# A change to a kernel

A Trainium2 kernel in raw Bass. Each change is traced through the code before it is run; then its result is given, and at the end why.

## The inputs

From the reference program:

~~~python
kernel_name = 'mk_gnn_resnorm_d2_gnn_r64_12c019'
_drawn_inputs = setup_inputs
def setup_inputs(seed: int=0):
    np.random.seed(seed)
    _w = jnp.asarray
    def _rec_inputs():
        import jax
        import jax.numpy as jnp
        _gk = jax.random.key(seed)
        x = 7.22e-05 + 1 * jax.random.normal(jax.random.fold_in(_gk, 1), (100000, 64), jnp.float32)
        src = jax.random.randint(jax.random.fold_in(_gk, 2), (50000,), 0, 100000, jnp.int32)
        dst = jnp.minimum((100000 * jax.random.uniform(jax.random.fold_in(_gk, 3), (50000,)) ** 2.0).astype(jnp.int32), 99999)
        _o = jnp.argsort(dst, stable=True)
        src = src[_o]
        dst = dst[_o]
        return (x, src, dst)
    x, src, dst = _rec_inputs()
    def _L0_gnn_setup():
        import jax, jax.numpy as jnp
        import numpy as np
        N = 2048
        IN_DIM = 64
        OUT_DIM = 64
        K = 6
        E = N * K
        key = jax.random.key(seed)
        k1, k2, k3, k4 = jax.random.split(key, 4)
        x = jax.random.normal(k1, (N, IN_DIM), dtype=jnp.float32)
        W = jax.random.normal(k2, (2 * IN_DIM, OUT_DIM), dtype=jnp.float32) / np.sqrt(2 * IN_DIM)
        b = jax.random.normal(k3, (OUT_DIM,), dtype=jnp.float32) * 0.01
        tgt = jnp.repeat(jnp.arange(N, dtype=jnp.int32), K)
        src = jax.random.randint(k4, (E,), 0, N, dtype=jnp.int32)
        edge_index = jnp.stack([tgt, src], axis=0)
        return {'x': x, 'W': W, 'b': b, 'edge_index': edge_index}
    _L0_gnn_all = _L0_gnn_setup()
    _L0_gnn_in = {k: v for k, v in _L0_gnn_all.items() if k in ('W', 'b')}
    del _L0_gnn_all
    def _L1_gnn_setup():
        import jax, jax.numpy as jnp
        import numpy as np
        N_NODES = 100000
        N_EDGES = 25000
        N_CHANNELS = 64
        HIDDEN_DIM = 32
        POLY_DEGREE = 5
        DEG_CLAMP = 1000000.0
        key = jax.random.key(seed)
        k1, k2, k3, k4, k5, k6 = jax.random.split(key, 6)
        x = jax.random.normal(k1, (N_NODES, N_CHANNELS), dtype=jnp.float32)
        edge_index = jax.random.randint(k2, (2, N_EDGES), 0, N_NODES, dtype=jnp.int32)
        fan1 = N_CHANNELS + 4
        W1 = jax.random.uniform(k3, (HIDDEN_DIM, fan1), jnp.float32, -1.0, 1.0) / np.sqrt(fan1)
        b1 = jax.random.uniform(k4, (HIDDEN_DIM,), jnp.float32, -1.0, 1.0) / np.sqrt(fan1)
        W2 = jax.random.uniform(k5, (POLY_DEGREE + 1, HIDDEN_DIM), jnp.float32, -1.0, 1.0) / np.sqrt(HIDDEN_DIM)
        b2 = jax.random.uniform(k6, (POLY_DEGREE + 1,), jnp.float32, -1.0, 1.0) / np.sqrt(HIDDEN_DIM)
        return {'x': x, 'edge_index': edge_index, 'W1': W1, 'b1': b1, 'W2': W2, 'b2': b2}
    _L1_gnn_all = _L1_gnn_setup()
    _L1_gnn_in = {k: v for k, v in _L1_gnn_all.items() if k in ('W1', 'b1', 'W2', 'b2')}
    del _L1_gnn_all
    return {'x': x, 'src': src, 'dst': dst, 'L0_gnn_W': _L0_gnn_in['W'], 'L0_gnn_b': _L0_gnn_in['b'], 'L1_gnn_W1': _L1_gnn_in['W1'], 'L1_gnn_b1': _L1_gnn_in['b1'], 'L1_gnn_W2': _L1_gnn_in['W2'], 'L1_gnn_b2': _L1_gnn_in['b2']}
def setup_inputs(seed=0):
    import zlib
    import numpy as np
    out = dict(_drawn_inputs(seed))
    spreads = {}
    factors = {'L0_gnn_b': 8.0}
    for name, (base, spread) in spreads.items():
        noise = np.random.default_rng([zlib.crc32(name.encode()), seed]).standard_normal(out[name].shape)
        drawn = base * np.exp(spread * noise) if base else spread * noise
        out[name] = jnp.asarray(drawn.astype(out[name].dtype))
    for name, factor in factors.items():
        out[name] = (out[name] * factor).astype(out[name].dtype)
    return out
~~~

## The kernel

This version passes the check below. Parts that the changes do not touch are left out, as marked.

~~~python
from contextlib import ExitStack, contextmanager
import concourse.bass as bass
from concourse import mybir
FP32, FP16, BF16 = mybir.dt.float32, mybir.dt.float16, mybir.dt.bfloat16
I32, U32, U8 = mybir.dt.int32, mybir.dt.uint32, mybir.dt.uint8
ALU = mybir.AluOpType
ACT = mybir.ActivationFunctionType
AX = mybir.AxisListType
ds = bass.ds
P = 128
N = 100000
C = 64
# ... lines 13 to 24 left out
ET = 392
EB = ET // 4
QB = 50
GT = 4
GPOS = GT * P
NG = 100
NT = NG * GT
NPOS = NG * GPOS
# ... lines 33 to 44 left out
ROUNDS = 49
TAIL_W = (NPOS + P - ROUNDS * 1024) * 3 * C // P
SPLIT = (0, 112, NP)
EARLY_D = 138
D_GT = 3
GATHERS = 220
LATE = 1
def bc(ap, n):
    return ap.unsqueeze(2).to_broadcast([ap.shape[0], ap.shape[1], n])
@contextmanager
def semaphores(nc):
    held = []
    def sem(name):
        held.append(nc.alloc_semaphore(name))
        return held[-1]
    yield sem
    nc.clear_and_free_semaphores(held)
    nc.all_engine_barrier()
class Names:
    pass
class Chain:
    def __init__(self, eng, sem):
        self.eng, self.sem, self.n = eng, sem, 0
    def __call__(self, instruction):
        instruction.then_inc(self.sem, 1)
# ... lines 70 to 75 stand in the diff
    return values
def node_dma(eng, sem, dst, src):
    for a, b in zip(SPLIT, SPLIT[1:]):
        eng.dma_start(dst(a, b), src(a, b)).then_inc(sem, 16)
def build(nc, x, src, dst, W0, b0, W1, b1, W2, b2, out):
    def dram(name, shape, dt):
        return nc.dram_tensor(name, shape, dt).ap()
    d = Names()
    d.x, d.src, d.dst, d.out = x, src, dst, out
    d.W0, d.b0, d.W1, d.b1, d.W2, d.b2 = W0, b0, W1, b1, W2, b2
    d.src_rows = dram("src_rows", [ET * P], FP32)
    d.hi_rows = dram("hi_rows", [ET * P], FP32)
    d.dst_hi_rows = dram("dst_hi_rows", [ET * P], FP32)
    d.rec = dram("rec", [REC, EXT], FP32)
    d.x_ext = dram("x_ext", [N + 1, EXTW], FP32)
    d.factor = dram("factor", [N, 1], FP32)
    d.tab = [dram("tab0", [NPOS + P, 2 * C], FP32), dram("tab1", [NPOS + P, 3 * C], FP32)]
    d.own = dram("own", [NPOS + P, 2 * C], FP32)
    with ExitStack() as keep:
        def sb(name, shape, dt=FP32):
            return keep.enter_context(nc.sbuf_tensor(name, shape, dt))
        k = Names()
        k.ident, k.upper, k.ones = sb("ident", [P, P]), sb("upper", [P, P]), sb("ones", [P, P])
        k.iota = sb("iota", [P, NR], FP16)
        k.D, k.spare = sb("D", [NP, NC]), [sb("last", [P, NC]), sb("idle", [P, NC])]
        k.last, k.idle = (t[0:NP, :] for t in k.spare)
# ... lines 102 to 105 left out
        with nc.sbuf_tensor("cont", [C, NPOS + 16], U8) as cont, ExitStack() as scope:
# ... lines 107 to 109 left out
            k.to, k.nd = sb("to", [P, NT], U32), sb("nd_rec", [P, NT, 4])
            k.Ds = sb("Ds", [P, NT])
            k.mean2, k.M2n = sb("mean2", [NP, NC]), sb("M2n", [NP, NC])
            with ExitStack() as mixed:
# ... lines 114 to 116 left out
                with ExitStack() as summed:
                    k.sums_ps = summed.enter_context(nc.psum_tensor("sums", [KN, BANK], FP32))
                    k.M2, k.total = (summed.enter_context(nc.sbuf_tensor(nm, [P, NG + 1, NST], FP32)) for nm in ("M2", "total"))
# ... lines 120 to 126 left out
            with (nc.sbuf_tensor("ahead", [P, ROUNDS * 4 * HT * C], FP32) as k.ahead,
                  nc.sbuf_tensor("late_to", [P, 4 * HT], U32) as k.late_to):
                sum_pass(nc, d, k, "H1", 1, gather=d.tab[1], chunks=(56, NCH), late=ROUNDS - LATE)
                results(nc, d, k)
def count_and_place(nc, d, k):
    with ExitStack() as scope:
        def sb(name, shape, dt=FP32):
            return scope.enter_context(nc.sbuf_tensor(name, shape, dt))
        sem = scope.enter_context(semaphores(nc))
# ... lines 136 to 153 left out
        x_at = sb("x_at", [P, ET], U32)
# ... lines 155 to 165 left out
        with (nc.sbuf_tensor("ids", [P, 2, BLK, P], I32) as ids,
              nc.sbuf_tensor("id_rows", [P, 2, BLK, P], FP32) as rows,
# ... lines 168 to 207 left out
            def _(dve):
# ... lines 209 to 223 left out
                dve.tensor_scalar(x_at[:, 0:ET], recs[:, 0:ET, 1], 0.0, None, ALU.max)
                dve.tensor_copy(edge_x[:, :, :, C:EXT].rearrange("p b j w -> p (b j) w"), recs[:, 0:ET, :])
# ... lines 226 to 244 left out
                    for b in range(BLK):
                        last = pe.transpose(tr_ps[:, which, b * P:(b + 1) * P], rows[:, which, b, :], k.ident[:])
                    last.then_inc(tr_done, 1)
            @block.sync
            def _(sp):
                sp.wait_ge(ids_blank, 1)
                full = E // P
                for which, v in enumerate((d.src, d.dst)):
                    for b in range(BLK - 1):
                        sp.dma_start(ids[:, which, b, :], v[b * P * P:(b + 1) * P * P].rearrange("(t e) -> t e", e=P)
                                     ).then_inc(ids_ready, 16)
                    t = (BLK - 1) * P
                    sp.dma_start(ids[0:full - t, which, BLK - 1, :], v[t * P:full * P].rearrange("(t e) -> t e", e=P)
                                 ).then_inc(ids_ready, 16)
                    sp.dma_start(ids[full - t:full - t + 1, which, BLK - 1, 0:E - full * P],
                                 v[full * P:E].unsqueeze(0)).then_inc(ids_ready, 16)
                sp.wait_ge(rows_ready, 1)
                for tab, rws in ((d.src_rows, rows[:, 0]), (d.hi_rows, hirow[:, 0]), (d.dst_hi_rows, hirow[:, 1])):
                    for b in range(BLK):
                        n = min(P, ET - b * P)
                        sp.dma_start(tab[b * P * P:(b * P + n) * P].rearrange("(t e) -> t e", e=P), rws[0:n, b, :]
                                     ).then_inc(rows_stored, 16)
                sp.wait_ge(rows_stored, 3 * BLK * 16)
        oh_ready, oh_used, far_done, dst_ready = (
            [sem(f"{nm}{s}") for s in range(2)] for nm in ("oh_ready", "oh_used", "far_done", "dst_ready"))
        zero_ready, counted, cch, fch, ych = sem("zero_ready"), sem("counted"), sem("cch"), sem("fch"), sem("ych")
# ... lines 271 to 277 stand in the diff
            ohd = isb("ohd", [P, 2, 4, NROW], BF16)
            ohc = isb("ohc", [P, 2, 4, 2, NR], BF16)
            far = isb("far", [P, 2, 4, NROW])
            zero = isb("zero", [P, BANK], BF16)
            cps = [inner.enter_context(nc.psum_tensor(f"cps{w}", [NP, 2, BANK], FP32)) for w in range(3)]
            block = inner.enter_context(nc.Block())
            @block.vector
            def _(dve):
                dve.memset(zero[:], 0.0).then_inc(zero_ready, 1)
                with dve.Fori(0, EB // 2) as i:
                    for u in range(2):
                        dve.wait_ge(oh_used[u], i)
                        for j in range(4):
                            t = ds(i * 2 + u + j * EB, 1)
                            dve.tensor_scalar(ohp[:, u, j], k.iota[:, 0:NROW], hi[:, 0, t], None, ALU.is_equal)
                            for w in range(2):
                                last = dve.tensor_scalar(ohc[:, u, j, w], k.iota[:], lo[:, w, t], None, ALU.is_equal)
                            last.then_inc(oh_ready[u], 1)
                link = Chain(dve, cch)
                dve.wait_ge(counted, 1)
                for w in range(3):
                    link(dve.tensor_copy(cnt[:, w].rearrange("p (h c) -> p h c", h=2), cps[w][:, :, 0:NR]))
# ... lines 300 to 310 stand in the diff
                    act.wait_ge(dst_ready[u], i)
                    for j in range(4):
                        last = act.activation(far[:, u, j], k.iota[:, 0:NROW], ACT.Abs, scale=-1.0,
                                              bias=hi[:, 1, ds(i * 2 + u + j * EB, 1)])
                    last.then_inc(far_done[u], 1)
                    act.wait_ge(far_done[u], i + 1)
                    act.wait_ge(oh_used[u], i)
                    act.activation(ohd[:, u], far[:, u], ACT.Relu, bias=1.0, scale=-1.0).then_inc(dst_ready[u], 1)
                act.wait_ge(init, 3)
                act.dma_start(d.x_ext[N:N + 1, :], x_pad[:]).then_inc(fills, 16)
                for t, width in ((d.tab[0], 2), (d.tab[1], 3), (d.own, 2)):
                    act.dma_start(t[ROUNDS * 1024:, :].rearrange("(p r) f -> p (r f)", p=P),
                                  zeros[:, 0:TAIL_W // 3 * width]).then_inc(fills, 16)
                with act.Fori(0, EB // 2) as i:
                    for s in range(2):
                        dst_rows(i, s)
            @block.sync
            def _(sp):
                parts = d.rec.rearrange("(p a r) f -> p a (r f)", p=P, r=REC_W)
                sp.wait_ge(init, 3)
                with sp.Fori(0, REC // P // REC_W) as c:
                    done, = settle(sp, k, c)
                    sp.wait_ge(dst_ready[0], done)
                    sp.dma_start(parts[:, ds(c, 1), :], rec0[:].rearrange("p r f -> p (r f)").unsqueeze(1)
                                 ).then_inc(rec_filled, 16)
            @block.tensor
            def _(pe):
# ... lines 338 to 341 left out
                with pe.Fori(0, EB // 2) as i:
# ... lines 343 to 358 left out
        with ExitStack() as inner:
            isb = lambda name, shape, dt=FP32: inner.enter_context(nc.sbuf_tensor(name, shape, dt))
# ... lines 361 to 367 left out
            byte, moved, near, flag = (isb(nm, [P, 2, 4]) for nm in ("byte", "moved", "near", "flag"))
# ... lines 369 to 376 left out
            def _(dve):
# ... lines 378 to 385 left out
                def classify(i, s, ahead):
# ... lines 387 to 402 left out
                    dve.tensor_scalar(near[:, s], moved[:, s], 1.0 / 512, ROUND, ALU.add, ALU.add).then_inc(near_ready[s], 1)
                    if ahead:
                        hot_bytes(i + 1, s)
                    dve.wait_ge(near_ready[s], i + 1)
                    dve.scalar_tensor_tensor(flag[:, s], near[:, s], ROUND, moved[:, s], ALU.subtract, ALU.is_gt
                                             ).then_inc(flagged[s], 1)
                    hot(i, s, 3)
                    dve.wait_ge(flagged[s], i + 1)
                    for j in range(4):
                        last = dve.tensor_scalar(ohp[:, s, j], k.iota[:, 0:NROW], hi[:, 0, ds(i * 8 + s * 4 + j, 1)],
                                                 flag[:, s, j:j + 1], ALU.is_equal, ALU.mult)
                    last.then_inc(weighted[s], 1)
                dve.memset(zero[:], 0.0).then_inc(zero_ready, 1)
                link(dve.tensor_tensor(both[:], cnt[:, 0], cnt[:, 1], ALU.add))
                link(dve.tensor_scalar(flags, both[:], 0.0, None, ALU.is_gt))
                link(dve.tensor_tensor(flags.rearrange("p (q b) -> p q b", b=8), flags.rearrange("p (q b) -> p q b", b=8),
                                       bit_weight[:].unsqueeze(1).to_broadcast([NP, 2 * QB, 8]), ALU.mult))
                link(dve.tensor_reduce(start[:, 1, 0:2 * QB], flags.rearrange("p (q b) -> p q b", b=8), AX.X, ALU.add))
                dve.tensor_copy(flag_tab[:].rearrange("p h q -> p (h q)"), start[:, 1, 0:2 * QB]).then_inc(flags_ready, 1)
                for s in range(2):
                    hot_bytes(0, s)
                with dve.Fori(0, LAST) as i:
                    for s in range(2):
                        classify(i, s, True)
                for s in range(2):
                    classify(LAST, s, False)
                dve.wait_ge(acted, 1)
                dve.tensor_scalar(act_in[:, 1].rearrange("p (h c) -> p h c", h=2), aps[:, :, 0:NR], 0.0, None, ALU.is_gt)
# ... lines 431 to 441 stand in the diff
                    act.wait_ge(hi_in[s], i * 16 + 16)
                    act.wait_ge(hiT_ready[1 - s], i + s)
                    for h in range(2):
                        act.activation(dist[:, h], hibc[0:NP, s], ACT.Abs, bias=part[0:NP, h:h + 1]
                                       ).then_inc(dist_done[s], 1)
                    act.wait_ge(dist_done[s], i * 2 + 2)
                    act.wait_ge(looked[s], i)
                    act.activation(hiT[:, s], dist[:], ACT.Relu, bias=1.0, scale=-1.0).then_inc(hiT_ready[s], 1)
                with act.Fori(0, EB // 2) as i:
                    for s in range(2):
                        rows(i, s)
            @block.sync
            def _(sp):
                def load(i, s):
                    twice, = settle(sp, k, i * 2)
                    sp.wait_ge(dist_done[s], twice)
                    sp.dma_start(hibc[:, s], d.dst_hi_rows[ds(i * (2 * GPOS) + s * GPOS, GPOS)].partition_broadcast(P)
                                 ).then_inc(hi_in[s], 16)
                sp.wait_ge(init, 3)
                with sp.Fori(0, EB // 2) as i:
                    for s in range(2):
                        load(i, s)
                sp.wait_ge(rec_filled, REC // P // REC_W * 16)
                sp.wait_ge(fills, n_fills)
            @block.tensor
            def _(pe):
# ... lines 468 to 487 left out
                with pe.Fori(0, LAST) as i:
# ... lines 489 to 497 left out
        with ExitStack() as inner:
            isb = lambda name, shape, dt=FP32: inner.enter_context(nc.sbuf_tensor(name, shape, dt))
            cum, part1 = isb("cum", [NP, 4, NC]), isb("part1", [NP, 4, NC])
            kind = isb("kind", [NP, 4, NC])
            near = start[:, 1]
# ... lines 503 to 506 left out
            def _(dve):
# ... lines 508 to 512 left out
                link(dve.tensor_tensor(kind[:, 0], near, inn[:], ALU.mult))
                dve.tensor_tensor(kind[:, 1], inn[:], kind[:, 0], ALU.subtract)
                link(dve.tensor_tensor(kind[:, 2], near, kind[:, 0], ALU.subtract))
# ... lines 516 to 562 left out
        with ExitStack() as inner:
            isb = lambda name, shape, dt=FP32: inner.enter_context(nc.sbuf_tensor(name, shape, dt))
# ... lines 565 to 573 left out
            at, rank, base = isb("at", [P, 2, 4]), isb("rank", [P, 2, 4]), isb("base", [P, 2, 4])
# ... lines 575 to 582 left out
            def _(sp):
                by_column = (d.x.rearrange("(p c) f -> p c f", c=NC), d.x_ext[0:N, :].rearrange("(p c) f -> p c f", c=NC))
                def widen(i, s):
                    before, = settle(sp, k, i * 32)
                    sp.wait_ge(wide_stored[s], before)
                    cols = ds(i * (2 * KN) + s * KN, KN)
                    node_dma(sp, wide_in[s], lambda a, b: wide[a:b, s, :, 0:C], lambda a, b: by_column[0][a:b, cols, :])
                def widened(i, s):
                    again, = settle(sp, k, i + 1)
                    sp.wait_ge(wide_ready[s], again)
                    cols = ds(i * (2 * KN) + s * KN, KN)
                    node_dma(sp, wide_stored[s], lambda a, b: by_column[1][a:b, cols, :], lambda a, b: wide[a:b, s])
                def rows(i, s):
                    before, twice = settle(sp, k, i, i * 2)
                    sp.wait_ge(rows_used[s], before)
                    sp.wait_ge(dist_done[s], twice)
                    for to, of in ((hibc, d.hi_rows), (srcbc, d.src_rows)):
                        sp.dma_start(to[:, s], of[ds(i * GPOS + s * (ET // 2 * P), GPOS)].partition_broadcast(P)
                                     ).then_inc(rows_in[s], 16)
                for s in range(2):
                    rows(0, s)
                sp.dma_start(d.factor.rearrange("(p c) f -> p (c f)", c=NC), k.D[:]).then_inc(factor_stored, 16)
                sp.wait_ge(wide_blank, 1)
                for s in range(2):
                    widen(0, s)
                rows(1, 0)
                widened(0, 0)
# ... lines 610 to 616 stand in the diff
                    rows(i + 1, 1)
                    widened(i, 1)
                    widen(i + 1, 0)
                widened(LAST, 0)
                widen(LAST, 1)
                widened(LAST, 1)
                widen(LAST + 1, 0)
                widened(LAST + 1, 0)
                widen(LAST + 1, 1)
                widened(LAST + 1, 1)
                for s in range(2):
                    sp.wait_ge(wide_stored[s], (EB // 2 + 1) * 32)
                sp.wait_ge(factor_stored, 16)
            @block.vector
            def _(dve):
                def ranks(i, s):
                    dve.wait_ge(rows_in[s], i * 32 + 32)
                    for j in range(4):
                        t, n = ds(i * 4 + s * (ET // 2) + j, 1), (j + 1) * P
                        last = dve.scalar_tensor_tensor(eq[:, j, 0:n], srcbc[:, s, 0:n], recs[:, t, 1],
                                                        mask[:, GPOS - n:GPOS], ALU.is_equal, ALU.mult,
                                                        accum_out=rank[:, s, j:j + 1])
                    last.then_inc(rows_used[s], 1)
                def hots(i, s):
                    dve.wait_ge(added[s], i)
                    for j in range(4):
                        t = ds(i * 4 + s * (ET // 2) + j, 1)
# ... lines 644 to 648 left out
                    dve.tensor_tensor(base[:, s], rank[:, s], pen[:, ds(i * 4 + s * (ET // 2), 4)], ALU.add
                                      ).then_inc(based[s], 1)
                def pick(i, s):
                    dve.wait_ge(onehots[s], i + 1)
                    for j in range(4):
                        dve.wait_ge(got[j], i * 2 + s + 1)
                        dve.scalar_tensor_tensor(picked[:, j], gps[j][:, 0:NR], 1.0, ohc[:, s, j],
                                                 ALU.mult, ALU.mult, accum_out=at[:, s, j:j + 1]
                                                 ).then_inc(got_read[j], 1)
                def positions(i, s):
# ... lines 659 to 662 left out
                    dve.tensor_tensor(pos[:, s], at[:, s], base[:, s], ALU.add).then_inc(pos_ready[s], 1)
                def turn(i, s, first=False):
                    ranks(i + s, 1 - s)
                    if not first:
# ... lines 667 to 677 left out
                turn(0, 0, first=True)
                turn(0, 1)
                with dve.Fori(1, LAST) as i:
# ... lines 681 to 687 left out
            def _(pe):
# ... lines 689 to 700 left out
                with pe.Fori(0, EB // 2) as i:
# ... lines 702 to 722 left out
            def _(act):
# ... lines 724 to 749 left out
                with act.Fori(0, LAST) as i:
# ... lines 751 to 764 left out
            def _(pool):
# ... lines 766 to 786 left out
                link(pool.tensor_scalar(plan[:, 4:5], span[:, 2:3], 1.0, float(ROUNDS - LATE), ALU.add, ALU.max))
# ... lines 788 to 799 left out
def staggered(eng, more, ns, *steps, ready=None, early=None, then=None):
    most = max(lag for lag, _ in steps)
    assert most <= ns
    for s in range(ns):
        for lag, step in steps:
            if s >= lag:
                step(0, s - lag)
# ... lines 807 to 810 left out
    with eng.Fori(0, more) as i:
        if ready:
            ready(i, i + 1)
        for s in range(ns):
            for lag, step in steps:
                step(i + 1, s - lag) if s >= lag else step(i, s - lag + ns)
    if ready:
        ready(more)
    for s in range(most):
        for lag, step in steps:
            if s < lag:
                step(more, s - lag + ns)
def pipeline(eng, groups, ns, *steps):
    most = max(lag for lag, _, _ in steps)
    head = -(-most // ns)
    assert all(last >= groups - 1 - lag for lag, last, _ in steps)
    def period(t, i=None):
        for lag, last, step in steps:
            g = t - lag
            if i is not None:
                step(i + g // ns, g % ns)
            elif 0 <= g <= last:
                step(g // ns, g % ns)
    for t in range(head * ns):
        period(t)
    with eng.Fori(head, groups // ns) as i:
        for s in range(ns):
# ... lines 838 to 843 stand in the diff
    assert (NG - 2) * GPOS >= E and NG * KN == NC
    with ExitStack() as scope:
        def sb(nm, shape, dt=FP32):
            return scope.enter_context(nc.sbuf_tensor(f"{nm}_M", shape, dt))
        def ps(nm, shape, n=2):
            return [scope.enter_context(nc.psum_tensor(f"{nm}{s}_M", shape, FP32)) for s in range(n)]
        sem = scope.enter_context(semaphores(nc))
        def slots(*names):
            return [[sem(f"{nm}{s}_M") for s in range(NS)] for nm in names]
        ids = sb("ids", [P, NS, GT, 2])
        behind = sb("behind", [P, NS, GT, 1])
        at = sb("at", [P, NS, GT], U32)
        rows = sb("rows", [P, NS, GT, EXTW])
        pair = sb("pair", [P, NS, GT, 2 * C])
        chunk = sb("chunk", [NP, NS, KN, C])
        st = sb("st", [P, NS, 2 * GT + KN, 6])
        delta, both, std, rstd, shift = (sb(nm, [P, NS, NST]) for nm in ("delta", "both", "std", "rstd", "shift"))
        far_a, far_b = sb("far_a", [P, NS, GT]), sb("far_b", [P, NS, GT])
        ends = sb("ends", [P, NS, GT])
        idle_r = sb("idle_r", [NP, NS, KN])
        xT = sb("xT", [EXT, 2, GPOS])
        pen = sb("pen", [C, 2, GPOS])
        lowest = sb("lowest", [P, 1])
        best = sb("best", [P, NS, GPOS])
        sums = sb("sums", [C, NS, GPOS])
# ... lines 869 to 872 left out
        ru, tu = sb("c_ru", [P, ROUNDS * 4 * HT]), sb("c_tu", [P, ROUNDS * 4 * HT])
# ... lines 874 to 890 left out
        M2c, total_c = k.M2[0:NP, 0:NG, 2 * GT:], k.total[0:NP, 0:NG, 2 * GT:]
# ... lines 892 to 894 left out
        def all_squares(eng):
            for s in range(NS):
                eng.wait_ge(M2_done[s], NG // NS + (1 if s == 0 else 0))
# ... lines 898 to 914 left out
        def behind_all(i, s):
            return isinstance(i, int) and i * NS + s == NG
        @block.sync
        def _(sp):
            by_column = d.x.rearrange("(p c) f -> p c f", c=NC)
            def load_ids(i, s):
                if not isinstance(i, int) or i:
                    before, = settle(sp, k, i * NS + (s - NS + 1))
                    sp.wait_ge(told, before)
                else:
                    settle(sp, k)
                with nc.allow_non_contiguous_dma(reason="two ids of each record"):
                    sp.dma_start(ids[:, s], d.rec[positions(i, s, 1), C:EXT].rearrange("(j p) f -> p j f", p=P)
                                 ).then_inc(ids_in[s], 16)
                    sp.dma_start(behind[:, s], d.rec[positions(i, s, 2), C + 1:EXT].rearrange("(j p) f -> p j f", p=P)
                                 ).then_inc(ids_in[s], 16)
            def load_x(i, s):
                before, = settle(sp, k, i)
                sp.wait_ge(u_done[s], before)
                sp.dma_start(pair[:, s, :, C:2 * C], d.rec[positions(i, s, 1), 0:C].rearrange("(j p) f -> p j f", p=P)
                             ).then_inc(x_in[s], 16)
            def load_chunk(i, s):
                before, = settle(sp, k, i)
                sp.wait_ge(chunk_summed[s], before)
                node_dma(sp, chunk_in[s], lambda a, b: chunk[a:b, s], lambda a, b: by_column[a:b, columns(i, s), :])
            def give(i, s):
                again, = settle(sp, k, i + 1)
                sp.wait_ge(far_back[s], again)
                sp.wait_ge(row_ready[s], again)
# ... lines 944 to 950 stand in the diff
        def _(pool):
            def gather(g):
                i, s = divmod(g, NS)
                pool.wait_ge(ids_ready[s], i + 1)
                if i:
                    pool.wait_ge(zT_done[s], i)
                    pool.wait_ge(far_ready[s], i)
                for j in range(GT):
                    pool.indirect_dma_start(
                        out=rows[:, s, j, :], out_offset=None, in_=d.x_ext,
                        in_offset=bass.IndirectOffsetOnAxis(ap=at[:, s, j:j + 1], axis=0),
                    ).then_inc(gathered[s], 16)
            def factor(t):
                pool.wait_ge(told, t // GT + 1)
                pool.indirect_dma_start(
                    out=k.Ds[:, t:t + 1], out_offset=None, in_=d.factor,
                    in_offset=bass.IndirectOffsetOnAxis(ap=k.to[:, t:t + 1], axis=0),
                    bounds_check=N - 1, oob_is_err=False,
                ).then_inc(d_all, 16)
            pool.memset(d_got[:], 1.0)
            pool.memset(k.Ds[:], 1e6).then_inc(d_blank, 1)
            pool.wait_ge(d_blank, 1)
            asked = 0
            for g in range(NG):
                gather(g)
# ... lines 976 to 982 left out
            pool.wait_ge(told, NG)
            with pool.Fori(0, pool.value_load(k.rounds[0:1, 7:8], min_val=1, max_val=(NT - EARLY_D) // D_GT)) as i:
# ... lines 985 to 998 left out
        def _(pe):
# ... lines 1000 to 1051 left out
            pipeline(pe, NG, NS, (4, LAST, product), (8, LAST, sum_rows), (3, LAST, turn), (5, LAST, best_back),
                     (4, LAST, combine), (5, LAST, sums_back), (4, NG - 1, sum_chunk))
        @block.scalar
        def _(act):
# ... lines 1056 to 1099 left out
            pipeline(act, NG, NS, (4, LAST, follow), (4, LAST, penalty), (4, LAST, far), (3, LAST, turned),
                     (7, LAST, make_rows), (4, LAST, pair_turned), (6, LAST, give_sums), (3, NG, deviation))
# ... lines 1102 to 1104 left out
        def _(dve):
# ... lines 1106 to 1115 left out
            def target(i, s):
                dve.wait_ge(ids_in[s], i * 32 + 32)
                dve.wait_ge(gathered[s], i * (GT * 16))
                dve.tensor_copy(at[:, s], ids[:, s, :, 0]).then_inc(ids_ready[s], 1)
# ... lines 1120 to 1191 left out
            pipeline(dve, NG, NS, (1, NG - 1, target), (3, NG - 1, mark), (4, NG, inverse), (6, LAST, first_layer), (4, NG, shifts),
                     (4, LAST, far_factors), (3, NG - 1, far_moments), (6, LAST, row_moments), (3, NG, chunk_moments),
                     (3, NG, moments), (4, LAST, running_max), (4, LAST, running_sum))
            link = Chain(dve, mch)
            all_squares(dve)
            dve.wait_ge(told, NG)
# ... lines 1198 to 1202 left out
            link(dve.scalar_tensor_tensor(tu[:], k.to[:, 0:ROUNDS * 4 * HT], FAR, ru[:], ALU.is_lt, ALU.mult,
# ... lines 1204 to 1221 left out
        sem = own.enter_context(semaphores(nc))
# ... lines 1223 to 1292 left out
HT = 2
HPOS = HT * P
def rounds_here(eng, k):
    first = eng.value_load(k.rounds[0:1, 0:1], min_val=2, max_val=ROUNDS)
    gap = eng.value_load(k.rounds[0:1, 5:6], min_val=0, max_val=ROUNDS - 2)
    return first, gap
def near_round(i, first, gap, top=ROUNDS - 1):
    if isinstance(i, int):
        return i
    return (i + ((i + (64 - first)) >> 6) * gap).with_bounds(min_val=0, max_val=top)
def other_round(i, first, gap, count):
    return (i + first + ((i + (64 - gap)) >> 6) * (count - first)).with_bounds(min_val=0, max_val=ROUNDS)
# ... lines 1305 to 1308 left out
def sum_pass(nc, d, k, name, coef, gather, chunks, store=None, late=None):
    NS = 4
    first, final = coef == 5, coef == 1
    width = gather.shape[1]
    with ExitStack() as scope:
# ... lines 1314 to 1317 left out
        sem = scope.enter_context(semaphores(nc))
        def slots(*names):
            return [[sem(f"{nm}{s}_{name}") for s in range(NS)] for nm in names]
        at = sb("at", [P, NS, HT], U32)
# ... lines 1322 to 1326 left out
        if final:
            Dk = sb("Dk", [P, ROUNDS * NS * HT])
# ... lines 1329 to 1347 left out
        if first:
            dev_done, made = sem("dev_done_H5"), sem("made_H5")
        stores = [t[:, C:2 * C] for t in d.tab] if first else [] if final else [store]
# ... lines 1351 to 1353 left out
        def rounds(eng):
            column = 2 if final else 0
            return eng.value_load(k.rounds[0:1, column:column + 1], min_val=2, max_val=ROUNDS)
        def placed(eng):
            if not final:
                return lambda i, top=None: i
            first, gap = rounds_here(eng, k)
            return lambda i, top=ROUNDS - 1: near_round(i, first, gap, top)
        def places_ready(eng, place):
            if not final:
                return None
            return lambda *turns: settle(eng, k, *(at for i in turns for at in (place(i), place(i, ROUNDS))))
        def rounds_more(eng):
            column = 3 if final else 1
            return eng.value_load(k.rounds[0:1, column:column + 1], min_val=1, max_val=ROUNDS - 1)
        @block.gpsimd
        def _(pool):
            n = rounds(pool)
            with pool.Fori(0, n) as i:
                for s in range(NS):
# ... lines 1374 to 1376 left out
                    for j in range(HT):
                        pool.indirect_dma_start(
                            out=rows[:, s, j, :], out_offset=None, in_=gather,
                            in_offset=bass.IndirectOffsetOnAxis(ap=at[:, s, j:j + 1], axis=0),
                        ).then_inc(gathered[s], 16)
        @block.scalar
        def _(act):
# ... lines 1384 to 1387 left out
            def load(i, s):
                act.wait_ge(node_away[s], i * 32)
                node_dma(act, node_in[s], lambda a, b: node[a:b, s], lambda a, b: by_column[0][a:b, columns(i, s), :])
# ... lines 1391 to 1408 left out
            if first:
                act.activation(k.dev[:], k.M2n[:], ACT.Sqrt, bias=k.coef[0:NP, 7:8], scale=1.0 / C).then_inc(dev_done, 1)
                act.wait_ge(made, 4)
            staggered(act, turns_of_four - 1, NS, (0, load), (2, result))
# ... lines 1413 to 1415 left out
        def _(dve):
            more, place = rounds_more(dve), placed(dve)
            if final:
                dve.tensor_scalar(Dk[:], k.nd[:, 0:ROUNDS * NS * HT, 0], k.coef[:, 1:2], None, ALU.mult)
            dve.memset(sums[:, NS - 1, HPOS - 1:HPOS], 0.0).then_inc(blank, 1)
            dve.wait_ge(blank, 1)
            def fetch(i, s):
                dve.wait_ge(gathered[s], i * (HT * 16))
                dve.tensor_copy(at[:, s], k.nd[:, position_tiles(place(i, ROUNDS), s), 1]).then_inc(at_ready[s], 1)
            def fetch_next(i, s):
                fetch(*((i, s + 1) if s + 1 < NS else (i + 1, 0)))
            def mix(i, s):
                dve.wait_ge(gathered[s], i * (HT * 16) + HT * 16)
                dve.wait_ge(z_ready[s], i)
                dve.scalar_tensor_tensor(value[:, s], rows[:, s, :, C:2 * C], k.coef[:, coef + 1:coef + 2] if not first else 1.0,
                                         rows[:, s, :, 0:C], ALU.mult, ALU.add).then_inc(value_ready[s], 1)
            def weigh(i, s):
                dve.wait_ge(zT_done[s], i)
                if first:
                    dve.wait_ge(gathered[s], i * (HT * 16) + HT * 16)
                    of, weight = rows[:, s, :, C:2 * C], k.nd[:, position_tiles(place(i), s), 0]
                else:
                    dve.wait_ge(value_ready[s], i + 1)
                    of, weight = value[:, s], k.nd[:, position_tiles(place(i), s), 3]
                dve.tensor_tensor(z[:, s], of, bc(weight, C), ALU.mult).then_inc(z_ready[s], 1)
            def weigh_both(i, s):
                dve.wait_ge(gathered[s], i * (HT * 16) + HT * 16)
                near = rows[:, s, :, 2 * C:3 * C]
                dve.tensor_tensor(near, near, bc(Dk[:, position_tiles(place(i), s)], C), ALU.mult).then_inc(near_ready[s], 1)
                dve.wait_ge(value_ready[s], i + 1)
                dve.wait_ge(zT_done[s], i)
                dve.tensor_tensor(z[:, s], value[:, s], bc(k.nd[:, position_tiles(place(i), s), 3], C), ALU.mult
# ... lines 1448 to 1452 left out
            def keep_ahead(i, s):
                dve.wait_ge(backT_done[s], i + 1)
                dve.wait_ge(own_in[s], i * 16 + 16)
                dve.scalar_tensor_tensor(k.ahead[:, ds(place(i) * (NS * HT * C) + s * (HT * C), HT * C)],
                                         own[:, s].rearrange("p j c -> p (j c)"), k.coef[:, 1:2], backT[s][:, 0:HT * C],
                                         ALU.mult, ALU.add).then_inc(back_ready[s], 1)
            def running_sum(i, s):
# ... lines 1460 to 1463 left out
                dve.tensor_tensor_scan(sums[:, s], k.cont[:, ds(place(i) * (NS * HPOS) + s * HPOS, HPOS)], zT[s][:, 0:HPOS],
                                       sums[:, prev, HPOS - 1:HPOS], ALU.mult, ALU.add).then_inc(scanned[s], 1)
            def give_back(i, s):
# ... lines 1467 to 1469 left out
                if first:
# ... lines 1471 to 1474 left out
            def dense_factors():
# ... lines 1476 to 1480 left out
                used = ROUNDS * NS * HT
# ... lines 1482 to 1504 left out
            if final:
                staggered(dve, more, NS, (0, fetch_next), (2, mix), (4, keep_ahead), (2, weigh_both), (3, running_sum),
                          (2, add_near), ready=places_ready(dve, place), **extra)
            elif first:
# ... lines 1509 to 1530 left out
        def _(sp):
            def load(i, s):
                before, = settle(sp, k, i)
                sp.wait_ge(back_ready[s], before)
                sp.dma_start(own[:, s], position_rows(own_sums, place(i), s)).then_inc(own_in[s], 16)
            def give(i, s):
# ... lines 1537 to 1544 left out
            n, more, place = rounds(sp), rounds_more(sp), placed(sp)
            if final:
                staggered(sp, more, NS, (0, load), ready=places_ready(sp, place))
            elif first:
                staggered(sp, more, NS, (0, load), (3, give))
            else:
                staggered(sp, more, NS, (0, give))
# ... lines 1552 to 1555 left out
def results(nc, d, k):
    NS = 4
    with ExitStack() as scope:
        def sb(nm, shape, dt=FP32):
            return scope.enter_context(nc.sbuf_tensor(f"{nm}_L", shape, dt))
        sem = scope.enter_context(semaphores(nc))
        def slots(*names):
            return [[sem(f"{nm}{s}_L") for s in range(NS)] for nm in names]
        to = sb("to", [P, NS, HT], U32)
        both_own = sb("own", [P, NS, HT, 2 * C])
        own, row = both_own[:, :, :, 0:C], both_own[:, :, :, C:2 * C]
        y, res = sb("y", [P, NS, HT, C]), sb("res", [P, NS, HT, C])
        st = sb("st", [P, NS, HT, 6])
        total, delta, both, M2, std, rstd, shift = (
            sb(nm, [P, NS, HT]) for nm in ("total", "delta", "both", "M2", "std", "rstd", "shift"))
        Dc = sb("Dc", [P, NT])
        own_in, y_done, small, M2_done, std_done, shift_done = slots(
            "own_in", "y_done", "small", "M2_done", "std_done", "shift_done")
        to_ready, res_ready, away = slots("to_ready", "res_ready", "away")
        blank = sem("blank_L")
        SMALL = 5
        block = scope.enter_context(nc.Block())
        def rounds(eng):
            return eng.value_load(k.rounds[0:1, 2:3], min_val=2, max_val=ROUNDS)
        def rounds_end(eng):
            return eng.value_load(k.rounds[0:1, 4:5], min_val=ROUNDS - LATE, max_val=ROUNDS + 1)
        def rounds_other(eng):
            return eng.value_load(k.rounds[0:1, 6:7], min_val=1, max_val=ROUNDS - 1)
        @block.sync
        def _(sp):
            def load(i, at, s):
                before, = settle(sp, k, i)
# ... lines 1588 to 1601 stand in the diff
            for j in range(NS * HT):
                pool.indirect_dma_start(
                    out=d.out, out_offset=bass.IndirectOffsetOnAxis(ap=k.late_to[:, j:j + 1], axis=0),
                    in_=k.late_row[:, j, :], in_offset=None, bounds_check=N - 1, oob_is_err=False,
                ).then_inc(k.late_away, 16)
            with pool.Fori(0, end) as i:
                pool.wait_ge(k.late_away, NS * HT * LATE * 16)
                for s in range(NS):
                    again, = settle(pool, k, i + 1)
                    pool.wait_ge(to_ready[s], again)
                    pool.wait_ge(res_ready[s], again)
                    for j in range(HT):
                        pool.indirect_dma_start(
                            out=d.out, out_offset=bass.IndirectOffsetOnAxis(ap=to[:, s, j:j + 1], axis=0),
                            in_=res[:, s, j, :], in_offset=None, bounds_check=N - 1, oob_is_err=False,
                        ).then_inc(away[s], 16)
            landed, = settle(pool, k, end * (HT * 16))
            for s in range(NS):
                pool.wait_ge(away[s], landed)
        @block.scalar
        def _(act):
            def target(i, at, s):
                act.wait_ge(away[s], i * (HT * 16))
                act.activation(to[:, s], k.to[:, position_tiles(at, s)], ACT.Copy).then_inc(to_ready[s], 1)
            def deviation(i, s):
# ... lines 1627 to 1636 left out
            def round_of(i, at):
                settle(act, k, i, at)
                for s in range(NS):
                    deviation(i, s)
                for s in range(NS):
                    target(i, at, s)
                    result(i, s)
            n, (first, gap) = rounds(act), rounds_here(act, k)
            with act.Fori(0, n) as i:
                round_of(i, near_round(i, first, gap))
            with act.Fori(0, rounds_other(act)) as i:
                round_of(i + n, other_round(i, first, gap, n))
        @block.vector
        def _(dve):
            n, (first, gap) = rounds(dve), rounds_here(dve, k)
            used = ROUNDS * NS * HT
# ... lines 1653 to 1655 left out
            def whole(i, at, s, part, factor):
                dve.wait_ge(own_in[s], i * 16 + 16)
                dve.wait_ge(res_ready[s], i)
                for j in range(HT):
                    last = dve.scalar_tensor_tensor(y[:, s, j], part(j), factor[:, ds(at * (NS * HT) + (s * HT + j), 1)],
                                                    row[:, s, j], ALU.mult, ALU.add)
                last.then_inc(y_done[s], 1)
            def whole_with_ahead(i, at, s):
                whole(i, at, s, lambda j: k.ahead[:, ds(at * (NS * HT * C) + (s * HT + j) * C, C)], k.Ds)
            def whole_without(i, at, s):
                whole(i, at, s, lambda j: own[:, s, j], Dc)
# ... lines 1667 to 1688 left out
            def round_of(i, at, make_rows):
                settle(dve, k, i, at)
                for s in range(NS):
                    make_rows(i, at, s)
# ... lines 1693 to 1697 left out
            with dve.Fori(0, n) as i:
                round_of(i, near_round(i, first, gap), whole_with_ahead)
            with dve.Fori(0, rounds_other(dve)) as i:
                round_of(i + n, other_round(i, first, gap, n), whole_without)
# ... lines 1702 to 1717 left out
~~~

## The check

Each version is built for the chip and then run in the instruction-level simulator with its race detector on. The run must end, and the outputs must be finite and agree with the reference within bounds. A version can fail by a data race, a semaphore race, a deadlock, NaN or inf, wrong values, a read of memory that it has not written, or a refusal by the build. The simulator fills memory that was never written with NaN and refuses most reads of bytes that still belong to an earlier tile.

## Change 1, to the kernel above

~~~diff
--- before.py
+++ after.py
@@ -70,6 +70,8 @@
         self.n += 1
         self.eng.wait_ge(self.sem, self.n)
 def settle(eng, k, *values):
+    if values and all(isinstance(v, int) for v in values):
+        return values
     for v in values:
         eng.lower_val(v)
     eng.wait_ge(k.begun, 1)
@@ -271,7 +273,7 @@
         pref_in, pref_out = sem("pref_in"), sem("pref_out")
         n_fills = 16 * 4
         pairs = lambda *names: [[sem(f"{nm}{s}") for s in range(2)] for nm in names]
-        x_gathered = sem("x_gathered")
+        x_gathered = [sem(f"x_gathered{s}") for s in range(4)]
         with ExitStack() as inner:
             isb = lambda name, shape, dt=FP32: inner.enter_context(nc.sbuf_tensor(name, shape, dt))
             ohp = isb("ohp", [P, 2, 4, NROW], BF16)
@@ -300,11 +302,14 @@
             @block.gpsimd
             def _(pool):
                 for t in range(GATHERS):
+                    if t >= 4:
+                        pool.wait_ge(x_gathered[t % 4], t // 4 * 16)
                     pool.indirect_dma_start(
                         out=edge_x[:, t // 4, t % 4, 0:C], out_offset=None, in_=d.x,
                         in_offset=bass.IndirectOffsetOnAxis(ap=x_at[:, t:t + 1], axis=0),
-                    ).then_inc(x_gathered, 16)
-                pool.wait_ge(x_gathered, GATHERS * 16)
+                    ).then_inc(x_gathered[t % 4], 16)
+                for s in range(4):
+                    pool.wait_ge(x_gathered[s], GATHERS // 4 * 16)
             @block.scalar
             def _(act):
                 def dst_rows(i, u):
@@ -431,11 +436,14 @@
             @block.gpsimd
             def _(pool):
                 for t in range(GATHERS, ET):
+                    if t >= 4:
+                        pool.wait_ge(x_gathered[t % 4], t // 4 * 16)
                     pool.indirect_dma_start(
                         out=edge_x[:, t // 4, t % 4, 0:C], out_offset=None, in_=d.x,
                         in_offset=bass.IndirectOffsetOnAxis(ap=x_at[:, t:t + 1], axis=0),
-                    ).then_inc(x_gathered, 16)
-                pool.wait_ge(x_gathered, ET * 16)
+                    ).then_inc(x_gathered[t % 4], 16)
+                for s in range(4):
+                    pool.wait_ge(x_gathered[s], ET // 4 * 16)
             @block.scalar
             def _(act):
                 def rows(i, s):
@@ -610,7 +618,7 @@
                 rows(1, 1)
                 widened(0, 1)
                 widen(1, 0)
-                with sp.Fori(1, LAST) as i:
+                for i in range(1, LAST):
                     rows(i + 1, 0)
                     widened(i, 0)
                     widen(i, 1)
@@ -838,6 +846,11 @@
             period(s, i)
     for t in range(groups, groups + most):
         period(t)
+def written_out(groups, ns, *steps):
+    for t in range(groups + max(lag for lag, _, _ in steps)):
+        for lag, last, step in steps:
+            if 0 <= t - lag <= last:
+                step((t - lag) // ns, (t - lag) % ns)
 def edge_pass(nc, d, k):
     NS = 4
     LAST = NG - 3
@@ -944,7 +957,7 @@
                 sp.dma_start(records(d.tab[1], i, s), given[:, s]).then_inc(row_away[s], 16)
                 sp.dma_start(records(d.tab[0], i, s), given[:, s, :, 0:2 * C]).then_inc(row_away[s], 16)
                 sp.dma_start(records(d.own, i, s), given[:, s, :, C:3 * C]).then_inc(row_away[s], 16)
-            pipeline(sp, NG, NS, (0, NG - 1, load_ids), (1, NG - 1, load_chunk), (2, LAST, load_x), (8, LAST, give))
+            written_out(NG, NS, (0, NG - 1, load_ids), (1, NG - 1, load_chunk), (2, LAST, load_x), (8, LAST, give))
             for s in range(NS):
                 sp.wait_ge(row_away[s], (LAST // NS + (1 if s <= LAST % NS else 0)) * 48)
         @block.gpsimd
@@ -1588,14 +1601,20 @@
                 sp.wait_ge(y_done[s], before)
                 sp.dma_start(both_own[:, s], position_rows(d.own, at, s)).then_inc(own_in[s], 16)
             n, (first, gap) = rounds(sp), rounds_here(sp, k)
-            with sp.Fori(0, n) as i:
-                at = near_round(i, first, gap)
+            end = rounds_end(sp)
+            def place(r):
+                near = r + ((r + (128 - first)) >> 7) * gap
+                other = r - n + first + ((r + (128 - n - gap)) >> 7) * (n - first)
+                return (near + ((r + (128 - n)) >> 7) * (other - near)).with_bounds(min_val=0, max_val=ROUNDS - 1)
+            sure = ROUNDS - LATE - 1
+            for r in range(sure):
+                at = r if r < 2 else place(r)
                 for s in range(NS):
-                    load(i, at, s)
-            with sp.Fori(0, rounds_other(sp)) as i:
-                at = other_round(i, first, gap, n)
+                    load(r, at, s)
+            with sp.Fori(0, end - sure) as i:
+                at = place(i + sure)
                 for s in range(NS):
-                    load(i + n, at, s)
+                    load(i + sure, at, s)
         @block.gpsimd
         def _(pool):
             end = rounds_end(pool)
~~~

### Trace

1. Hunks in order.
 (a) `settle` returns at once when every value is a Python int, skipping `lower_val` and `eng.wait_ge(k.begun, 1)`.
 (b) `x_gathered` becomes four semaphores.
 (c) The first gather block, t = 0..219, waits per semaphore and ends with four waits.
 (d) The second gather block, t = 220..391, does the same.
 (e) The SP loop `for i in range(1, LAST)` replaces a hardware loop around `rows`, `widened` and `widen`.
 (f) `written_out` is a new fully unrolled form of `pipeline`.
 (g) The SP queue of `edge_pass` uses it for `load_ids`, `load_chunk`, `load_x` and `give`.
 (h) The SP queue of `results` loads 47 rounds unrolled, and then `end - sure` rounds in a loop, with a new `place`.

2. Hunk (a). Can a caller lose a needed order? `begun` is waited on at the constant 1 and never at a count, so the wait cannot hand over a particular buffer. Its increment stands in omitted lines. Callers unpack `before, = settle(...)` or `before, twice = settle(...)`; `values` is a tuple of the same length, so both work. The bare call in `load_ids` for i = 0, `settle(sp, k)`, has empty `values` and still reaches the `begun` wait. In `edge_pass` that is the first thing SP does. An int needs no lowering into a register. Each data wait stays, for example `sp.wait_ge(wide_stored[s], before)`.

3. Hunks (b) to (d), with counts. Semaphore 0 serves t = 0, 4, 8 and so on. At t = 4, `pool.wait_ge(x_gathered[0], 16)` waits for gather 0. At t = 100 it waits for 25*16 = 400, the 25 earlier gathers on that semaphore. At t = 219, semaphore 3 waits for 54*16 = 864. The closing waits need 220//4*16 = 880 each; 220 is divisible by 4, so each semaphore received 55 gathers. The second block begins at t = 220 with 220 % 4 = 0 and a wait for 55*16 = 880, already met. At t = 391 the wait is 97*16 = 1552, and the end needs 98*16 = 1568 = 392/4*16. No semaphore has two gathers in flight, which fits the Trainium skill's DMA page: it wants one semaphore per in-flight slot, because early engine completions of a later DMA can fill an earlier count. The destinations `edge_x[:, t // 4, t % 4, 0:C]` are all different.

4. Could the new Pool waits form a cycle? The gathers read `d.x` and `x_at`, written before this block, and Pool waits only on its own earlier DMAs. They drain without help. Three more semaphores are allocated in the function's scope; the total held there cannot be formed from the printed lines. All four enter `held` and are cleared after their last waits.

5. Hunk (e). `LAST` is in omitted lines, but the final wait `(EB // 2 + 1) * 32` is 50*32, so turns 0..49 are stored on each slot. The tail ends at `widen(LAST + 1, 1)`, so LAST = 48. The unrolled loop covers i = 1..47, the same trips as `sp.Fori(1, LAST)`. For i = 1: `rows(2, 0)` waits for `rows_used[0]` at 2 and `dist_done[0]` at 4; `widened(1, 0)` waits for `wide_ready[0]` at 2; `widen(1, 1)` waits for `wide_stored[1]` at 32. For i = 47, `rows(48, 0)` waits at 48 and 96. These are the formulas of the loop. `ds` with plain ints was already used by `rows(0, s)`.

6. Hunks (f) and (g). Does the order of issue change? With most lag 8 and NS = 4, `pipeline` has head = 2: t = 0..7 written out, 8..99 looped, 100..107 written out. Each period runs the steps in listed order with g = t - lag. `written_out` runs t = 0..107, the same order, guarded by `0 <= t - lag <= last`. At t = 8 the calls are load_ids(2,0), load_chunk(1,3), load_x(1,2), give(0,0). At t = 50: load_ids(12,2), load_chunk(12,1), load_x(12,0), give(10,2). At t = 99: load_ids(24,3), load_chunk(24,2), load_x(24,1), give(22,3). At t = 105 only give(24,1), group 97, remains. Nothing is dropped or added.

7. Does `load_ids` treat int i > 0 correctly? `if not isinstance(i, int) or i:` takes the waiting arm. At i = 2, s = 0, `told` must reach 5, as in the looped form. `positions` and `records` are omitted; the old head and tail already passed them ints. The last row waits follow unchanged arithmetic.

8. Hunk (h), round mapping. For r < n, `(r + (128 - n)) >> 7` has an operand in 79..127 and gives 0, so the result is `near`. For r >= n the operand is 128 or a little above and gives 1, so the result is `near + (other - near)` = other. Within near, r < first gives r, otherwise r + gap, as `near_round` does. Within other, i = r - n gives i + first, plus n - first once i >= gap, as `other_round` does. The shifted values stay between 34 and 175, never negative and never reaching 256. `other` can be negative for r < n, for instance r = 2, n = 40, first = 5 gives -33, but the factor is then 0. For r = 0 and 1, `at = r` holds since first has minimum 2.

9. Number of rounds and bound. `sure` = 49 - 1 - 1 = 47, and `rounds_end` has minimum 48, so the loop runs at least once. Pool consumes `end` rounds while ScalarE makes n + rounds_other, so these totals agree. The omitted plan lines hold the definition, while the printed line forms span + 1 with floor 48. The narrower bound ROUNDS - 1 = 48 would be exceeded only at r = 49, which needs end = 50. Are there so many near rounds on this data? Likely not, so end = 48 is expected and the last r is 47.

10. Buffer reuse in that load. `both_own[:, s]` is overwritten in round r after `sp.wait_ge(y_done[s], r)`, where the vector queue gives one `y_done` per round. The vector queue waits for `own_in[s]` at r*16+16. One load per slot is in flight. For int r, `at` is lowered after the wait, as in the old code where `settle` took only i.

11. Can the build refuse the address arithmetic? The old code already multiplies two run-time expressions, shifts, subtracts from an int and applies `with_bounds`. New are int plus expression, the deeper product, and 45 separate expressions on SP. Whether their registers run out cannot be settled from the printed lines.

12. Weighing. No step reaches a race, lost wait, wrong row or cycle. The riskiest new access is the read of `d.own` at `place(r)`; its rows agree with `near_round` and `other_round`, and reuse is closed by `sp.wait_ge(y_done[s], before)`. The forecast is a pass, with the remaining doubt on register use at build.

Verdict before the run: it passes the check (chance of passing: 75 in 100).

### Result

The version passed the check. It also gave the right result on a Trainium2 chip.

## Why change 1 passed

A near version failed with a semaphore race:

~~~text
SemaphoreRace: Pool (I-382) waits for semaphore $132 x_gathered >= 16, which can be met by Pool (I-373) (incremented it to 16) and also by Pool (I-379) (incremented it to 48): on hardware the wait may pass after either.
~~~

From that version to this one:

~~~diff
--- before.py
+++ after.py
@@ -274,5 +274,5 @@
         n_fills = 16 * 4
         pairs = lambda *names: [[sem(f"{nm}{s}") for s in range(2)] for nm in names]
-        x_gathered = sem("x_gathered")
+        x_gathered = [sem(f"x_gathered{s}") for s in range(4)]
         with ExitStack() as inner:
             isb = lambda name, shape, dt=FP32: inner.enter_context(nc.sbuf_tensor(name, shape, dt))
@@ -303,11 +303,12 @@
             def _(pool):
                 for t in range(GATHERS):
-                    if t >= 3:
-                        pool.wait_ge(x_gathered, (t - 2) * 16)
+                    if t >= 4:
+                        pool.wait_ge(x_gathered[t % 4], t // 4 * 16)
                     pool.indirect_dma_start(
                         out=edge_x[:, t // 4, t % 4, 0:C], out_offset=None, in_=d.x,
                         in_offset=bass.IndirectOffsetOnAxis(ap=x_at[:, t:t + 1], axis=0),
-                    ).then_inc(x_gathered, 16)
-                pool.wait_ge(x_gathered, GATHERS * 16)
+                    ).then_inc(x_gathered[t % 4], 16)
+                for s in range(4):
+                    pool.wait_ge(x_gathered[s], GATHERS // 4 * 16)
             @block.scalar
             def _(act):
@@ -436,11 +437,12 @@
             def _(pool):
                 for t in range(GATHERS, ET):
-                    if t >= 3:
-                        pool.wait_ge(x_gathered, (t - 2) * 16)
+                    if t >= 4:
+                        pool.wait_ge(x_gathered[t % 4], t // 4 * 16)
                     pool.indirect_dma_start(
                         out=edge_x[:, t // 4, t % 4, 0:C], out_offset=None, in_=d.x,
                         in_offset=bass.IndirectOffsetOnAxis(ap=x_at[:, t:t + 1], axis=0),
-                    ).then_inc(x_gathered, 16)
-                pool.wait_ge(x_gathered, ET * 16)
+                    ).then_inc(x_gathered[t % 4], 16)
+                for s in range(4):
+                    pool.wait_ge(x_gathered[s], ET // 4 * 16)
             @block.scalar
             def _(act):
~~~

The change could most easily have broken in the throttle on the Pool gathers. `pool.wait_ge(x_gathered[t % 4], t // 4 * 16)` keeps it right: at t = 4 semaphore 0 has received only gather 0, so 16 can come from nothing else. At every later t all earlier gathers on that semaphore are demanded before the next is issued, so each has one gather in flight.

The near version kept one semaphore and `pool.wait_ge(x_gathered, (t - 2) * 16)`. At t = 3 it asks for 16 while gathers 0, 1 and 2 may be in flight. The message names wait I-382 at 16, which I-373 (to 16) and I-379 (to 48) can both meet; these are likely the gathers t = 0 and t = 2. The rule comes from the message and from the Trainium skill's DMA page: completions of a later DMA, ordered neither after the wait nor after the increments that it counts, can fill an earlier count; a semaphore for each in-flight slot avoids this. The original kernel shared one semaphore safely because its printed waits asked for the full total, `GATHERS * 16` and `ET * 16`. The other hunks keep issue order and counts, apart from the `begun` waits that `settle` now skips; that the round total in `results` is unchanged rests on left-out plan lines.

The trace in hindsight. The forecast was right. Step 3 decided it; its counts 16, 400, 864, 880, 1552 and 1568 recount correctly, as do the group indices in step 6 and the shifts in step 8. Step 2 does not show "so the wait cannot hand over a particular buffer": a wait at 1 can order work before that increment, whose lines are left out. Step 9 guesses "so end = 48 is expected", and its agreement of totals rests on left-out plan lines; step 5 infers LAST = 48 from the final wait, consistently. Step 5 misnames the end of the tail: the last call is `widened(LAST + 1, 1)`, and `widen(LAST + 1, 1)` stands just before it, which leaves LAST = 48 unchanged. The passing run settles, for these inputs, the skipped `begun` wait, the bound in `place`, and the register doubt of step 11. Step 12 names `place(r)` as riskiest; the near version failed at the gathers instead.

To carry over. When DMAs on a queue are throttled to a few in flight, check that each increment that a wait does not count is ordered after the wait or after the increments that it counts: one semaphore per in-flight slot, or a wait for the full total issued so far, gives this.
